# A change to a kernel

A Trainium2 kernel in raw Bass. Each change is traced through the code before it is run; then its result is given, and at the end why.

## The inputs

From the reference program:

~~~python
kernel_name = 'mk_seq_preln_d1_jaxref_r8_e30e4d'
~~~

The reference program's inputs, by name, type and shape:

~~~text
L0_attn_resid_stream: float32 [4, 1024, 128]
L0_attn_attn_mask: int32 [2, 256]
L0_attn_W_q: float32 [16, 128, 64]
L0_attn_W_k: float32 [16, 128, 64]
L0_attn_W_v: float32 [16, 128, 64]
L0_attn_W_o: float32 [16, 64, 128]
L0_attn_b_q: float32 [16, 64]
L0_attn_b_k: float32 [16, 64]
L0_attn_b_v: float32 [16, 64]
L0_attn_b_o: float32 [128]
L0_attn_ln_w: float32 [128]
L0_attn_ln_b: float32 [128]
L0_ffn_enc_W: float32 [128, 256]
L0_ffn_enc_b: float32 [256]
L0_ffn_s2c_W: float32 [256, 64]
L0_ffn_s2c_b: float32 [64]
L0_ffn_rW1: float32 [64, 64]
L0_ffn_rb1: float32 [64]
L0_ffn_rW2: float32 [64, 8]
L0_ffn_rb2: float32 [8]
L0_ffn_We1: float32 [8, 64, 128]
L0_ffn_be1: float32 [8, 128]
L0_ffn_We2: float32 [8, 128, 64]
L0_ffn_be2: float32 [8, 64]
L0_ffn_c2s_W: float32 [64, 256]
L0_ffn_c2s_b: float32 [256]
L0_ffn_dec_W: float32 [256, 128]
L0_ffn_dec_b: float32 [128]
L0_ffn_ln_g: float32 [128]
L0_ffn_ln_b: float32 [128]
~~~

## The kernel

This version passes the check below. Parts that the changes do not touch are left out, as marked.

~~~python
from contextlib import ExitStack
import numpy as np
import concourse.bass as bass
from concourse import mybir
F32 = mybir.dt.float32
F32R = mybir.dt.float32r
ACT = mybir.ActivationFunctionType
ALU = mybir.AluOpType
AXIS_X = mybir.AxisListType.X
P = 128
B, S, D = 4, 1024, 128
NH, DH = 16, 64
HP = NH // 2
STEPS = B * HP
QT = S // P
UNITS = 2 * QT
NT = B * S // P
CH = 512
NC = B * S // CH
TC = CH // P
HID, M, E, EH = 256, 64, 8, 128
HB = HID // P
LOW = 32
EPS = 1e-5
GSTEPS = 14
BIG = 3.0e38
TURNS = 8 + 16
HALF_TURNS = TURNS // 2
def build_program(nc, a, out):
    with ExitStack() as ctx:
        def sb(name, shape, dt=F32):
            return ctx.enter_context(nc.sbuf_tensor(name, shape, dt))
        def sem(name):
            return ctx.enter_context(nc.semaphore(name))
        X = sb("X", [P, NT, D])
        xt_dram = nc.dram_tensor("xt_scratch", (P, B * S), F32, kind="Internal").ap()
        IDENT = sb("IDENT", [P, P])
        MASK = sb("MASK", [P, S])
        WO = sb("WO", [P, HP, D])
        WV = sb("WV", [P, NH, DH])
        BV = sb("BV", [P, NH * DH])
        BO = sb("BO", [P, D])
        BQK = sb("BQK", [P, NH])
        BQKS = [sb(f"BQKS{i}", [P, 2]) for i in range(2)]
        QKSCALE = sb("QKSCALE", [P, 1])
        LNW = sb("LNW", [P, 1])
        LNB = sb("LNB", [P, 1])
        EPST = sb("EPST", [P, 1])
        EPS4 = sb("EPS4", [P, 1])
        WQK = [sb(f"WQK{i}", [P, 2, P]) for i in range(2)]
        XTB = [sb(f"XTB{i}", [P, S]) for i in range(2)]
        RAW = sb("RAW", [P, 2, CH])
        RH = sb("RH", [P, 2, S], F32R)
        RL = sb("RL", [P, 2, S], F32R)
        QS = [sb(f"QS{i}", [P, 2, S], F32R) for i in range(2)]
        KH = [sb(f"KH{i}", [P, 2, S], F32R) for i in range(2)]
        KL = [sb(f"KL{i}", [P, 2, S], F32R) for i in range(2)]
        V = [sb(f"V{i}", [P, QT, P]) for i in range(2)]
        SSB = [sb(f"SSB{i}", [P, S]) for i in range(2)]
        PR = [sb(f"PR{i}", [P, S]) for i in range(4)]
        NM = sb("NM", [P, 2 * UNITS])
        L = sb("L", [P, 2 * UNITS])
        RCP = sb("RCP", [P, 2, 8])
        RX = [sb(f"RX{i}", [P, TC, 2, DH]) for i in range(2)]
        RSB = [sb(f"RSB{i}", [P, CH]) for i in range(2)]
        ZN = [sb(f"ZN{i}", [P, CH]) for i in range(2)]
        PT = [sb("PT0", [P, 2, 4, CH]), sb("PT1", [P, 2, 8, CH])]
        NST = PR[3][:, 0:6 * NT].rearrange("p (t c) -> p t c", c=6)
        NMV = PR[3][:, 6 * NT:8 * NT].rearrange("p (t c) -> p t c", c=2)
        NSD, NRS, NVAR, NSD2, NRS2, NSCALE = (PR[3][:, (8 + i) * NT:(9 + i) * NT] for i in range(6))
        NY = [SSB[b % 2][:, :].rearrange("p (t d) -> p t d", d=D) for b in range(B)]
        XST = [XTB[0][:, :], PR[0][:, :], PR[1][:, :], V[1][:, :, :].rearrange("p t d -> p (t d)")]
        LOWER = sb("LOWER", [P, E, E])
        WE1_RAW = XTB[0][:, :].rearrange("p (e h) -> p e h", e=E)
        W2 = XTB[1][:, 0:E * M].rearrange("p (e m) -> p e m", e=E)
        DECW = XTB[1][:, 512:768].rearrange("p (m d) -> p m d", m=HB)
        C2SW = XTB[1][:, 768:1024]
        wv = WV[:, :, :].rearrange("p h e -> p (h e)")
        ENCW = wv[:, 0:256]
        S2CW = wv[:, 256:512].rearrange("p (m c) -> p m c", m=HB)
        DECB = wv[:, 512:640]
        LNG = wv[:, 640:768]
        LNBB = wv[:, 768:896]
# ... lines 84 to 90 left out
        SPREAD = KL[0][:, 0, :].rearrange("p (e m) -> p e m", e=E)
        GSTACK = KL[0][:, 1, P:P + CH]
        HIGH = KL[0][:, 0, :]
        HIGH1 = KL[0][:, 1, 0:P]
        ONES = BV[:, 128:256]
        FST = BV[:, 256:256 + 6 * NT].rearrange("p (t c) -> p t c", c=6)
        FMV = BV[:, 448:448 + 2 * NT].rearrange("p (t c) -> p t c", c=2)
        FSD, FRS = BV[:, 512:512 + NT], BV[:, 544:544 + NT]
        CH_ = [KH[0][:, i, 0:CH] for i in range(2)]
        CL_ = [KH[0][:, i, CH:S] for i in range(2)]
        tiled = lambda f: f.rearrange("p (t d) -> p t d", d=P)
        YF, YT = tiled(RAW[:, 0, :]), RAW[:, 1, :]
        ET = [RH[:, 0, i * CH:(i + 1) * CH].bitcast(F32) for i in range(2)]
        C32, T1 = (RH[:, 1, i * CH:(i + 1) * CH].bitcast(F32) for i in range(2))
        GP = tiled(RL[:, 0, 0:CH].bitcast(F32))
        small = lambda i, n=TC * E: RL[:, 0, CH + i:CH + i + n].bitcast(F32)
        twice = lambda x: x[:, :, 0:2 * LOW].rearrange("p t (r e) -> p t r e", r=2)[:, :, :, 0:E]
        per = lambda x: x.rearrange("p (t e) -> p t e", e=E)
        LG, LM, EX, PB, RK, G1 = (per(small(32 * i)) for i in range(6))
        MX, SUM, RSUM, GS, RG = (small(192 + 4 * i, TC) for i in range(5))
        GR, EQ = (RL[:, 1, 256 * i:256 * i + TC * E * E].bitcast(F32).rearrange("p (t e f) -> p t e f", e=E, f=E) for i in range(2))
        F = [PT[1][:, i // 8, i % 8, :] for i in range(11)]
        H, GH, O, SMT = F[0:2], F[2:6], F[6], F[7:9]
        DT, DD = tiled(F[10]), tiled(PT[0][:, 0, 0, :])
        NRM, PRO, OUT = tiled(SSB[0][:, 0:CH]), tiled(SSB[0][:, CH:S]), tiled(SSB[1][:, 0:CH])
        ST2, MV2, SD2, RS2 = (sb("ST2", [P, TC, 6]), sb("MV2", [P, TC, 2]), sb("SD2", [P, TC]), sb("RS2", [P, TC]))
        SP_ = [ctx.enter_context(nc.psum_tensor(f"SPS{i}", [P, S], F32)) for i in range(2)]
        TB = [ctx.enter_context(nc.psum_tensor(f"TB{i}", [P, CH], F32)) for i in range(2)]
        Z = ctx.enter_context(nc.psum_tensor("Z", [P, CH], F32))
        MB = ctx.enter_context(nc.psum_tensor("MB", [P, CH], F32))
        GB = [SP_[0][:, 0:CH], SP_[0][:, CH:S]]
        A0, A1 = SP_[1][:, 0:CH], SP_[1][:, CH:S]
        const_loaded = sem("const_loaded"); bqk_loaded = sem("bqk_loaded")
        x_loaded = [sem(f"x_loaded{b}") for b in range(B)]
        scale_set = sem("scale_set")
        mask_step = sem("mask_step")
        pool_const = sem("pool_const")
        ln_loaded = sem("ln_loaded")
        ln_stats = sem("ln_stats"); ln_aggr = sem("ln_aggr"); ln_sd = sem("ln_sd"); ln_step = sem("ln_step")
        ln_y = sem("ln_y")
        xt_turned = sem("xt_turned"); xt_ready = sem("xt_ready"); bo_added = sem("bo_added")
        xt_stored = [sem(f"xt_stored{b}") for b in range(B)]
        staged = [sem(f"staged{i}") for i in range(2)]
        qks_ready = [sem(f"qks_ready{i}") for i in range(2)]
        qks_first = [sem(f"qks_first{c}") for c in range(2)]
        qk_filled = sem("qk_filled"); qk_evac = sem("qk_evac")
        v_filled = sem("v_filled"); v_evac = sem("v_evac")
        rounded = sem("rounded"); split_done = sem("split_done")
        s_filled = sem("s_filled"); s_masked = sem("s_masked"); exp_done = sem("exp_done")
        t_filled = sem("t_filled"); t_copied_act = sem("t_copied_act"); t_copied_dve = sem("t_copied_dve")
        pv_done = sem("pv_done"); zn_done = sem("zn_done")
        rcp_done = sem("rcp_done"); rx_ready = sem("rx_ready")
        r_filled = sem("r_filled"); r_evac = sem("r_evac")
        out_filled = sem("out_filled"); out_evac = sem("out_evac")
        f_loaded = sem("f_loaded"); f_high = sem("f_high"); f_weights = sem("f_weights"); zeroed = sem("zeroed")
        f_sums = sem("f_sums"); f_biases = sem("f_biases")
        f_stats = sem("f_stats"); f_aggr = sem("f_aggr"); f_sd = sem("f_sd"); f_rs = sem("f_rs")
        f_centred = sem("f_centred"); f_y = sem("f_y")
        f_turned = sem("f_turned"); f_yt = sem("f_yt"); f_enc = sem("f_enc"); f_et = sem("f_et")
        f_s2c = sem("f_s2c"); f_c32 = sem("f_c32"); f_cl = sem("f_cl")
        f_r1 = sem("f_r1"); f_t1 = sem("f_t1"); f_lg = sem("f_lg"); gate_step = sem("gate_step"); f_ex = sem("f_ex")
        f_gates = sem("f_gates"); f_gt = sem("f_gt"); f_ghigh = sem("f_ghigh"); f_glow = sem("f_glow"); f_spread = sem("f_spread")
        f_h = sem("f_h"); f_g = sem("f_g"); f_relu = sem("f_relu"); f_gh = sem("f_gh"); f_w2 = sem("f_w2"); f_o = sem("f_o")
        f_c2s = sem("f_c2s"); f_smt = sem("f_smt"); f_dec = sem("f_dec")
        f_d = sem("f_d"); f_dt = sem("f_dt")
        g_stats = sem("g_stats"); g_aggr = sem("g_aggr"); g_sd = sem("g_sd"); g_rs = sem("g_rs"); g_y = sem("g_y")
        nrm_free = sem("nrm_free"); f_shifted = sem("f_shifted"); f_out = sem("f_out"); stored = sem("stored")
        lower_set = sem("lower_set")
        def wait(eng, s, value):
            if not isinstance(value, int) or value > 0:
                eng.wait_ge(s, value)
        block = ctx.enter_context(nc.Block())
        def each_step(eng, body):
            body(0, 0, 0, True, False)
            with eng.Fori(0, STEPS // 2 - 1) as j:
                body(j * 2 + 1, j, 1, False, False)
                body(j * 2 + 2, j + 1, 0, False, False)
            body(STEPS - 1, STEPS // 2 - 1, 1, False, True)
        FNORM = (slice(0, NT - QT), slice(NT - QT, NT))
        NORM_TILES = (slice(0, QT), slice(QT, NT))
        ZN0 = 1
        G6, G7 = 3, 4
        VALUES_0 = {15: (0, 1)}
        PREV_VALUES = {0: [(0, (2, 3))], 4: [(1, (0, 1, 2))], 7: [(1, (3, 4, 5))], 10: [(1, (6, 7))]}
        def turns_of(n):
            t = n // 2
            if n < 8:
                return [(n, 0, t + 1)]
            return [(8 + 2 * (n - 8), 0, 4), (9 + 2 * (n - 8), 4, t - 3)]
        def each_chunk(eng, body):
            body(0, 0, True, False)
            with eng.Fori(0, NC // 2 - 1) as j:
                body(j * 2 + 1, 1, False, False)
                body(j * 2 + 2, 0, False, False)
            body(NC - 1, 1, False, True)
        def spread_count(par, half):
            return (half + (1 if par else 0)) * 96
        def staged_count(par, half):
            return (half + 1) * 64 - (32 if par == 0 else 0)
        FFN_LOADS = 27
        def stage(sp, it, par):
            pair = it % HP
            b = (it // HP) % B
            sp.dma_start(WQK[par][:, :, 0:DH], a["W_q"][bass.ds(pair * 2, 2), :, :].rearrange("h d e -> d h e")).then_inc(staged[par], 16)
            sp.dma_start(WQK[par][:, :, DH:P], a["W_k"][bass.ds(pair * 2, 2), :, :].rearrange("h d e -> d h e")).then_inc(staged[par], 16)
            if not (isinstance(it, int) and it == 0):
                sp.dma_start(BQKS[par][:, :], BQK[:, bass.ds(pair * 2, 2)]).then_inc(staged[par], 16)
                sp.dma_start(XTB[par][:, :], xt_dram[:, bass.ds(b * S, S)]).then_inc(staged[par], 16)
        def spread(sp, it, par):
            sp.wait_ge(split_done, (it + 1) * 4)
            sp.nop(nofuse=True)
            wait(sp, s_filled, (it - 1) * UNITS)
            for dst, src in spread_pairs(par):
                sp.dma_start(dst.bitcast(F32), src.bitcast(F32)).then_inc(qks_ready[par], 16)
        def spread_pairs(par):
            lo, hi = slice(0, DH), slice(DH, P)
            return ((QS[par][lo], RH[lo]), (QS[par][hi], RL[lo]),
                    (KH[par][lo], RH[hi]), (KH[par][hi], RH[hi]),
                    (KL[par][lo], RL[hi]), (KL[par][hi], RL[hi]))
        @block.sync
        def _(sp):
            x_tiles = a["x"].rearrange("b (t p) d -> p (b t) d", p=P)
            def load_x(b):
                sp.dma_start(X[:, b * QT:(b + 1) * QT, :], x_tiles[:, b * QT:(b + 1) * QT, :]).then_inc(x_loaded[b], 16)
            load_x(0)
            sp.dma_start(LNW[:, :], a["ln_w"].rearrange("(d o) -> d o", o=1)).then_inc(ln_loaded, 16)
            sp.dma_start(LNB[:, :], a["ln_b"].rearrange("(d o) -> d o", o=1)).then_inc(ln_loaded, 16)
            sp.dma_start(BQK[0:DH, :], a["b_q"].rearrange("h e -> e h"), allow_slow_non_contiguous=True).then_inc(bqk_loaded, 16)
            sp.dma_start(BQK[DH:P, :], a["b_k"].rearrange("h e -> e h"), allow_slow_non_contiguous=True).then_inc(bqk_loaded, 16)
            stage(sp, 0, 0)
            load_x(1)
            sp.dma_start(WV[:, :, :], a["W_v"].rearrange("h d e -> d h e")).then_inc(const_loaded, 16)
            sp.dma_start(BV[:, :], a["b_v"].rearrange("h e -> (h e)").partition_broadcast(P)).then_inc(const_loaded, 16)
            sp.dma_start(BO[:, :], a["b_o"].partition_broadcast(P)).then_inc(const_loaded, 16)
            load_x(2)
            load_x(3)
            sp.dma_start(WO[:, :, :], a["W_o"].rearrange("(p h) e d -> (h e) p d", h=2)).then_inc(const_loaded, 16)
            def store_xt(b):
                sp.wait_ge(xt_ready, 2 * b + 2)
                sp.dma_start(xt_dram[:, b * S:(b + 1) * S], XST[b]).then_inc(xt_stored[b], 16)
# ... lines 231 to 243 left out
            def body(it, half, par, first, last):
                if not last:
                    sp.wait_ge(v_filled, (it + 1) * 2)
                    stage(sp, it + 2, par)
                    spread(sp, it + 1, 1 - par)
# ... lines 249 to 252 left out
            sp.wait_ge(zeroed, 1)
            col = lambda x: x.rearrange("(o p) -> p o", o=1)
            n = 0
            for dst, src in [(WE1_RAW[r], a["We1"].rearrange("e m h -> m e h")) for r in (slice(0, M), slice(M, P))] + \
# ... lines 257 to 274 left out
            def store(c):
                sp.wait_ge(f_out, c + 1)
                sp.dma_start(out_tiles[:, bass.ds(c * TC, TC), :], OUT).then_inc(stored, 16)
# ... lines 278 to 280 left out
        def expand(gp, it, g):
            gp.wait_ge(rcp_done, it * 2 + g + 1)
            wait(gp, r_filled, it * 2 + (1 if g else -1))
            gp.nop(nofuse=True)
            gp.tensor_copy(RX[g][:, :, :, :], RCP[:, g, :].rearrange("p (t h) -> p t h", h=2).unsqueeze(3).broadcast_to([P, TC, 2, DH])).then_inc(rx_ready, 1)
# ... lines 286 to 301 left out
        def _(gp):
# ... lines 303 to 318 left out
            for b in range(B):
                gp.wait_ge(ln_y, 2 * b + 2)
                gp.tensor_tensor(X[:, b * QT:(b + 1) * QT, :], X[:, b * QT:(b + 1) * QT, :],
                                 BO[:, :].unsqueeze(1).broadcast_to([P, QT, D]), ALU.add).then_inc(bo_added, 1)
            def body(it, half, par, first, last):
                if not last:
                    split(gp, it + 1, half, par, (0, 1))
                if not first:
                    expand(gp, it - 1, 1)
                if not last:
                    split(gp, it + 1, half, par, (2, 3))
                expand(gp, it, 0)
            each_step(gp, body)
            def norm_in(c, k):
                wait(gp, f_turned, k)
                gp.tensor_tensor(YF, X[:, bass.ds(c * TC, TC), :],
                                 FMV[:, bass.ds(c * TC, TC), 0:1].broadcast_to([P, TC, D]), ALU.subtract).then_inc(f_centred, 1)
                gp.wait_ge(f_centred, k + 1)
                gp.tensor_tensor(YF, YF, FRS[:, bass.ds(c * TC, TC)].unsqueeze(2).broadcast_to([P, TC, D]), ALU.mult).then_inc(f_y, 1)
            def finish(c):
                gp.wait_ge(g_y, c + 1)
                gp.tensor_tensor(PRO, NRM, LNG.unsqueeze(1).broadcast_to([P, TC, D]), ALU.mult).then_inc(nrm_free, 1)
                gp.wait_ge(nrm_free, c + 2)
                gp.tensor_tensor(OUT, PRO, LNBB.unsqueeze(1).broadcast_to([P, TC, D]), ALU.add).then_inc(f_shifted, 1)
                gp.wait_ge(f_shifted, c + 1)
                gp.tensor_tensor(OUT, OUT, X[:, bass.ds(c * TC, TC), :], ALU.add).then_inc(f_out, 1)
                gp.wait_ge(stored, (c + 1) * 16)
# ... lines 346 to 354 left out
            def chunk(c, par, first, last):
                if not last:
                    norm_in((c + 2) % NC, c + 2)
                if first:
                    gp.wait_ge(f_rs, 2)
                else:
                    finish(c - 1)
            each_chunk(gp, chunk)
            finish(NC - 1)
        def pe_qk(pe, par, s, bank=MB):
            h, c = s % 2, s // 2
            pe.matmul(bank[:, :], WQK[par][:, h, :], XTB[par][:, c * CH:(c + 1) * CH], start=True, stop=True).then_inc(qk_filled, 1)
        def pe_v(pe, it, par, s, bank=MB):
            for k in range(TC):
                t = s * TC + k
                last = pe.matmul(bank[:, k * P:(k + 1) * P], XTB[par][:, t * P:(t + 1) * P],
                                 WV[:, bass.ds((it % HP) * 2, 2), :].rearrange("p h e -> p (h e)"), start=True, stop=True)
            last.then_inc(v_filled, 1)
        def pe_scores(pe, it, par, n):
            t, h = n // 2, n % 2
            w = (t + 1) * P
            for c0 in range(0, w, CH):
                wc = max(min(CH, w - c0), 256)
                pe.matmul(SP_[n % 2][:, c0:c0 + wc], QS[par][:, h, t * P:(t + 1) * P], KH[par][:, h, c0:c0 + wc], start=True, stop=False)
                last = pe.matmul(SP_[n % 2][:, c0:c0 + wc], QS[par][:, h, t * P:(t + 1) * P], KL[par][:, h, c0:c0 + wc], start=False, stop=True)
            last.then_inc(s_filled, 1)
        def pe_turn(pe, it, n):
            pe.wait_ge(exp_done, it * UNITS + n + 1)
            for idx, j0, nb in turns_of(n):
                wait(pe, t_copied_act if idx % 2 == 0 else t_copied_dve, it * HALF_TURNS + idx // 2)
                for k in range(nb):
                    last = pe.transpose(TB[idx % 2][:, k * P:(k + 1) * P], PR[n % 4][:, (j0 + k) * P:(j0 + k + 1) * P], IDENT[:, :])
                last.then_inc(t_filled, 1)
        def pe_values(pe, it, par, g, j):
            if j == 0:
                done = it * HALF_TURNS + (4 if g == 0 else HALF_TURNS)
                pe.wait_ge(t_copied_act, done)
                pe.wait_ge(t_copied_dve, done)
                pe.wait_ge(v_evac, (it + 1) * 2)
                wait(pe, zn_done, it * 2 + g)
            off = (j - g * TC) * P if j >= g * TC else 0
            nj = (g + 1) * TC
            for h in range(2):
                last = pe.matmul(Z[h * DH:(h + 1) * DH, off:CH], V[par][:, j, h * DH:(h + 1) * DH], PT[g][:, h, j, off:CH],
                                 start=(j == 0), stop=(j == nj - 1))
            if j == nj - 1:
                last.then_inc(pv_done, 1)
        def pe_spread_sums(pe, it, g):
            pe.wait_ge(rx_ready, it * 2 + g + 1)
            for i in range(TC):
                last = pe.transpose(MB[:, i * P:(i + 1) * P], RX[g][:, i, :, :].rearrange("p h e -> p (h e)"), IDENT[:, :])
            last.then_inc(r_filled, 1)
        def pe_out(pe, it, g):
            pe.wait_ge(zn_done, it * 2 + g + 1)
            for i in range(TC):
                last = pe.matmul(MB[:, i * P:(i + 1) * P], ZN[g][:, i * P:(i + 1) * P],
                                 WO[:, bass.ds(it % HP, 1), :].rearrange("p o d -> p (o d)"), start=True, stop=True)
            last.then_inc(out_filled, 1)
        def pe_slot(pe, it, half, par, first, last, n):
# ... lines 414 to 457 left out
            for g, js in PREV_VALUES.get(n, ()):
                if not first:
                    for j in js:
                        pe_values(pe, it - 1, 1 - par, g, j)
            for j in VALUES_0.get(n, ()):
                pe_values(pe, it, par, 0, j)
        def pe_norm_turn(pe, k):
            pe.wait_ge(f_y, k + 1)
            wait(pe, f_t1, k)
            for i in range(TC):
                last = pe.transpose(A0[:, i * P:(i + 1) * P], YF[:, i, :], IDENT[:, :])
            last.then_inc(f_turned, 1)
        def pe_encode(pe, c):
            pe.wait_ge(f_yt, c + 1)
            wait(pe, gate_step, c * GSTEPS - GSTEPS + 1)
            for m, bank in ((0, A1), (1, A0)):
                pe.matmul(bank, ENCW[:, m * P:(m + 1) * P], YT, start=True, stop=True).then_inc(f_enc, 1)
        def pe_cont(pe, c):
            pe.wait_ge(f_et, c * 2 + 2)
            for m in range(HB):
                last = pe.matmul(A1, S2CW[:, m, :], ET[m], start=(m == 0), stop=(m == HB - 1))
            last.then_inc(f_s2c, 1)
        def pe_router(pe, c, par):
            pe.wait_ge(f_cl, c + 1)
            pe.matmul(A0, RW1, CH_[par], start=True, stop=False)
            pe.matmul(A0, RW1, CL_[par], start=False, stop=True).then_inc(f_r1, 1)
        def pe_logits(pe, c):
            pe.wait_ge(f_t1, c + 1)
            for k in range(TC):
                last = pe.matmul(A1[:, k * E:(k + 1) * E], T1[:, k * P:(k + 1) * P], RW2, start=True, stop=True)
            last.then_inc(f_lg, 1)
        def pe_gate_turn(pe, c):
            pe.wait_ge(f_gates, c + 1)
            wait(pe, f_gh, c * E - 1)
            for k in range(TC):
                last = pe.transpose(GB[0][:, k * P:(k + 1) * P], GP[:, k, :], IDENT[:, :])
            last.then_inc(f_gt, 1)
        def pe_hidden(pe, c, par, e):
            wait(pe, f_relu, c * E + e - 1)
            pe.matmul(TB[e % 2][:, :], WE1[:, e, :], CH_[par], start=True, stop=False)
            pe.matmul(TB[e % 2][:, :], WE1[:, e, :], CL_[par], start=False, stop=True).then_inc(f_h, 1)
        def pe_gates(pe, c, e):
            if e == 0:
                pe.wait_ge(f_glow, c + 1)
            wait(pe, f_gh, c * E + e - 1)
            pe.matmul(GB[e % 2], SPREAD[0:2 * LOW, e, :], GSTACK[0:2 * LOW], start=True, stop=True).then_inc(f_g, 1)
        def pe_experts(pe, c, p):
            pe.wait_ge(f_gh, c * E + 2 * p + 2)
            if p == 0:
                wait(pe, f_o, c)
            for e in (2 * p, 2 * p + 1):
                last = pe.matmul(Z[(e % 2) * M:(e % 2 + 1) * M, :], W2[:, e, :], GH[e % 4], start=(p == 0), stop=(e == E - 1))
            if p == E // 2 - 1:
                for be2 in (BE2H, BE2L):
                    last = pe.matmul(Z[0:M, :], be2[0:2 * LOW], GSTACK[0:2 * LOW], start=False, stop=be2 is BE2L)
            last.then_inc(f_w2, 1)
        def pe_c2s(pe, c, m, bank=MB):
            if m == 0:
                pe.wait_ge(f_o, c + 1)
            elif bank is MB:
                pe.wait_ge(f_smt, c * 2 + 1)
            pe.matmul(bank[:, :], C2SW[:, m * P:(m + 1) * P], O, start=True, stop=True).then_inc(f_c2s, 1)
        def pe_decode(pe, c):
            pe.wait_ge(f_smt, c * 2 + 2)
            for k in range(TC):
                for m in range(HB):
                    last = pe.matmul(MB[:, k * P:(k + 1) * P], SMT[m][:, k * P:(k + 1) * P], DECW[:, m, :], start=(m == 0), stop=(m == HB - 1))
            last.then_inc(f_dec, 1)
        @block.tensor
        def _(pe):
            pe.wait_ge(pool_const, 1)
            def turn_norm(b):
                for r in range(2):
                    pe.wait_ge(ln_y, 2 * b + r + 1)
                    if b >= 2:
                        pe.wait_ge(xt_ready, 2 * (b - 2) + r + 1)
                    for k in range(r * TC, (r + 1) * TC):
                        last = pe.transpose(SP_[b % 2][:, k * P:(k + 1) * P], NY[b][:, k, :], IDENT[:, :])
                    last.then_inc(xt_turned, 1)
            turn_norm(0)
            pe.wait_ge(staged[0], 32)
            for s in range(4):
                pe.wait_ge(xt_ready, 1 + s // 2)
                if s >= 2:
                    pe.wait_ge(rounded, s - 1)
                pe_qk(pe, 0, s, (MB, Z)[s % 2])
            pe.wait_ge(const_loaded, 16 * 4)
            pe.wait_ge(rounded, 4)
            pe_v(pe, 0, 0, 0)
            pe_v(pe, 0, 0, 1, Z)
            turn_norm(1)
            turn_norm(2)
            turn_norm(3)
            pe.wait_ge(xt_ready, 2 * B)
            def body(it, half, par, first, last):
                for n in range(UNITS):
                    pe_slot(pe, it, half, par, first, last, n)
            each_step(pe, body)
            it, par = STEPS - 1, 1
            pe_turn(pe, it, UNITS - 3)
            pe_values(pe, it, par, 0, 2)
            pe_values(pe, it, par, 0, 3)
            pe.wait_ge(s_masked, STEPS * UNITS)
            pe.wait_ge(f_weights, 7)
            pe.matmul(GB[0][:, 0:D], ONES, DECW[:, 0, :], start=True, stop=False)
            pe.matmul(GB[0][:, 0:D], ONES, DECW[:, 1, :], start=False, stop=True)
            pe.matmul(GB[0][:, D:D + 8], S2CW[:, 0, :], ONES[:, 0:8], start=True, stop=False)
            pe.matmul(GB[0][:, D:D + 8], S2CW[:, 1, :], ONES[:, 0:8], start=False, stop=True).then_inc(f_sums, 1)
            pe_norm_turn(pe, 0)
            pe_turn(pe, it, UNITS - 2)
            pe_encode(pe, 0)
            pe_turn(pe, it, UNITS - 1)
            pe.wait_ge(r_evac, STEPS * 2 - 1)
            pe_out(pe, it, 0)
            for j in range(QT // 2):
                pe_values(pe, it, par, 1, j)
            pe_cont(pe, 0)
            for j in range(QT // 2, QT):
                pe_values(pe, it, par, 1, j)
            pe.wait_ge(out_evac, STEPS * 2 - 1)
            pe_spread_sums(pe, STEPS - 1, 1)
            pe_router(pe, 0, 0)
            pe.wait_ge(r_evac, STEPS * 2)
            pe_out(pe, it, 1)
            pe_logits(pe, 0)
            pe_norm_turn(pe, 1)
            pe.wait_ge(t_copied_act, STEPS * HALF_TURNS)
            pe.wait_ge(t_copied_dve, STEPS * HALF_TURNS)
            pe.wait_ge(out_evac, STEPS * 2)
            pe.wait_ge(f_biases, 2)
            pe.wait_ge(f_spread, 1)
            def chunk(c, par, first, last):
                for e in (0, 1):
                    pe_hidden(pe, c, par, e)
                if not first:
                    pe_c2s(pe, c - 1, 0)
                pe_gate_turn(pe, c)
                if not last:
                    pe_encode(pe, c + 1)
                if not first:
                    pe_c2s(pe, c - 1, 1)
                for e in (0, 1):
                    pe_gates(pe, c, e)
                for e in (2, 3):
                    pe_hidden(pe, c, par, e)
                if not last:
                    pe_cont(pe, c + 1)
                for e in (2, 3):
                    pe_gates(pe, c, e)
                pe_experts(pe, c, 0)
                if not first:
                    pe_decode(pe, c - 1)
                for e in (4, 5):
                    pe_hidden(pe, c, par, e)
                if not last:
                    pe_router(pe, c + 1, 1 - par)
                for e in (4, 5):
                    pe_gates(pe, c, e)
                pe_experts(pe, c, 1)
                if not last:
                    pe_logits(pe, c + 1)
                for e in (6, 7):
                    pe_hidden(pe, c, par, e)
                for e in (6, 7):
                    pe_gates(pe, c, e)
                pe_experts(pe, c, 2)
                if not last:
                    pe_norm_turn(pe, c + 2)
                pe_experts(pe, c, 3)
            each_chunk(pe, chunk)
            pe_c2s(pe, NC - 1, 0)
            pe_c2s(pe, NC - 1, 1, A0)
            pe_decode(pe, NC - 1)
        def copy_turn(eng, which, it, n):
            t, h = n // 2, n % 2
            g, tq = t // TC, t % TC
            for idx, j0, nb in turns_of(n):
                if idx % 2 == which:
                    eng.wait_ge(t_filled, it * TURNS + idx + 1)
                    dst = PT[g][:, h, j0:j0 + nb, tq * P:(tq + 1) * P]
                    src = TB[idx % 2][:, 0:nb * P].rearrange("p (j q) -> p j q", q=P)
                    if which == 0:
                        eng.activation(dst, src, ACT.Copy).then_inc(t_copied_act, 1)
                    else:
                        eng.tensor_copy(dst, src).then_inc(t_copied_dve, 1)
        def dve_reciprocal(v, it, g, par):
            v.wait_ge(exp_done, it * UNITS + 8 * g + 8)
            wait(v, rx_ready, it * 2 + (1 if g else -1))
            c0 = par * UNITS + g * 8
            v.reciprocal(RCP[:, g, :], L[:, c0:c0 + 8]).then_inc(rcp_done, 1)
        def dve_zn(v, it, g):
            v.wait_ge(pv_done, it * 2 + g + 1)
            v.wait_ge(r_evac, it * 2 + g + 1)
            v.tensor_tensor(ZN[g][:, :], Z[:, :], RSB[g][:, :], ALU.mult).then_inc(zn_done, 1)
        def dve_out(v, it, g):
            v.wait_ge(out_filled, it * 2 + g + 1)
            xs = X[:, bass.ds((it // HP) * QT + g * TC, TC), :]
            v.tensor_tensor(xs, xs, MB[:, :].rearrange("p (t d) -> p t d", d=D), ALU.add).then_inc(out_evac, 1)
        def dve_v(v, it, par, s, bank=MB):
            v.wait_ge(v_filled, it * 2 + s + 1)
            wait(v, pv_done, (it - 1) * 2)
            v.tensor_tensor(V[par][:, s * TC:(s + 1) * TC, :], bank[:, :].rearrange("p (t d) -> p t d", d=P),
                            BV[:, bass.ds((it % HP) * P, P)].unsqueeze(1).broadcast_to([P, TC, P]), ALU.add).then_inc(v_evac, 1)
        def dve_prepare(v, n):
            if n == 0:
                v.wait_ge(f_high, 2)
                v.tensor_tensor(QS[0][M:P, 0, :], XTB[0][M:P, :], HIGH[M:P].bitcast(F32), ALU.subtract).then_inc(f_weights, 1)
            if n == 1:
                v.wait_ge(f_high, 4)
                v.tensor_tensor(RW1[M:P], RW1_RAW[M:P], HIGH1[M:P].bitcast(F32), ALU.subtract).then_inc(f_weights, 1)
                v.tensor_copy(BE2H[0:2 * LOW], BE2[0:2 * LOW]).then_inc(f_high, 1)
                v.wait_ge(f_high, 5)
                v.tensor_tensor(BE2L[0:2 * LOW], BE2[0:2 * LOW], BE2H[0:2 * LOW].bitcast(F32), ALU.subtract).then_inc(f_weights, 1)
                for w in (ENCB, C2SB, S2CW, DECW):
                    v.tensor_scalar(w, w, 0.5, None, ALU.mult).then_inc(f_weights, 1)
        def dve_biases(v):
            v.wait_ge(f_sums, 1)
            v.tensor_tensor(DECB, DECB, GB[0][:, 0:D], ALU.add).then_inc(f_biases, 1)
            v.tensor_tensor(S2CB, S2CB, GB[0][:, D:D + 1], ALU.add).then_inc(f_biases, 1)
        def f_norm_stats(v, tiles):
            for t in tiles:
                v.bn_stats(FST[:, t, :], X[:, t, :]).then_inc(f_stats, 1)
            for t in tiles:
                v.wait_ge(f_stats, t + 1)
                v.bn_aggr(FMV[:, t, :], FST[:, t, :]).then_inc(f_aggr, 1)
        def f_norm_scale(v, i):
            v.wait_ge(f_sd, i + 1)
            v.reciprocal(FRS[:, FNORM[i]], FSD[:, FNORM[i]]).then_inc(f_rs, 1)
        def dve_slot(v, it, half, par, first, last, n):
            w = (n // 2 + 1) * P
            v.wait_ge(s_filled, it * UNITS + n + 1)
            wait(v, exp_done, it * UNITS + n - 1)
            v.nop(nofuse=True)
            v.tensor_tensor_reduce(out=SSB[n % 2][:, 0:w], in0=SP_[n % 2][:, 0:w], in1=MASK[:, S - w:S], scale=1.0, scalar=BIG,
                                   op0=ALU.add, op1=ALU.min, accum_out=NM[:, par * UNITS + n:par * UNITS + n + 1]).then_inc(s_masked, 1)
            if not first:
                if n == ZN0:
                    dve_zn(v, it - 1, 0)
                if n == 1:
                    dve_reciprocal(v, it - 1, 1, 1 - par)
                if n == 5:
                    v.wait_ge(bo_added, B)
                    dve_out(v, it - 1, 0)
                if n == 11:
                    dve_zn(v, it - 1, 1)
                if n == 13:
                    dve_out(v, it - 1, 1)
            if n == 9:
                dve_reciprocal(v, it, 0, par)
            if n == 14 and first:
                v.wait_ge(xt_stored[B - 1], 16)
            if n in (14, 15) and not last:
                dve_v(v, it + 1, 1 - par, n - 14)
            if last and n == 0:
                v.wait_ge(v_evac, STEPS * 2)
                v.memset(BV[:, 0:P], 0.0).then_inc(zeroed, 1)
                v.memset(ONES, 1.0).then_inc(zeroed, 1)
                v.wait_ge(qks_ready[1], spread_count(1, half))
                v.memset(GP, 0.0).then_inc(zeroed, 1)
            if last and n in (12, 14):
                dve_prepare(v, (n - 12) // 2)
            if last and n == 15:
                f_norm_scale(v, 0)
            if n >= 3:
                copy_turn(v, 1, it, n - 3)
            elif not first:
                copy_turn(v, 1, it - 1, UNITS + n - 3)
            if last and 1 <= n <= 8:
                if n == 1:
                    v.wait_ge(out_evac, (STEPS - QT) * 2)
                f_norm_stats(v, range(3 * n - 3, 3 * n))
        def gates_1(v, c):
            v.wait_ge(f_lg, c + 1)
            s = c * GSTEPS
            v.tensor_tensor(LG, per(A1[:, 0:TC * E]), RB2.unsqueeze(1).broadcast_to([P, TC, E]), ALU.add).then_inc(gate_step, 1)
            v.wait_ge(gate_step, s + 1)
            v.tensor_reduce(MX, LG, AXIS_X, ALU.max).then_inc(gate_step, 1)
            v.wait_ge(gate_step, s + 2)
            v.tensor_tensor(LM, LG, MX.unsqueeze(2).broadcast_to([P, TC, E]), ALU.subtract).then_inc(gate_step, 1)
        def gates_2(v, c, beside=()):
            s = c * GSTEPS + 3
            beside = dict(beside)
            over = lambda x: x.unsqueeze(2).broadcast_to([P, TC, E])
            first = PB.unsqueeze(3).broadcast_to([P, TC, E, E])
            other = PB.unsqueeze(2).broadcast_to([P, TC, E, E])
            def step(op, n):
                op.then_inc(gate_step, 1)
                if n in beside:
                    beside[n]()
                v.wait_ge(gate_step, s + n)
            v.wait_ge(f_ex, c + 1)
            step(v.tensor_reduce(SUM, EX, AXIS_X, ALU.add), 1)
            step(v.reciprocal(RSUM, SUM), 2)
            step(v.tensor_tensor(PB, EX, over(RSUM), ALU.mult), 3)
            step(v.tensor_tensor(EQ, other, first, ALU.is_equal), 4)
            step(v.tensor_tensor(EQ, EQ, LOWER[:, :, :].unsqueeze(1).broadcast_to([P, TC, E, E]), ALU.mult), 5)
            step(v.tensor_tensor(GR, other, first, ALU.is_gt), 6)
            step(v.tensor_tensor(GR, GR, EQ, ALU.add), 7)
            step(v.tensor_reduce(RK, GR, AXIS_X, ALU.add), 8)
            step(v.scalar_tensor_tensor(G1, RK, 1.5, PB, ALU.is_lt, ALU.mult), 9)
            step(v.tensor_reduce(GS, G1, AXIS_X, ALU.add), 10)
            step(v.reciprocal(RG, GS), 11)
            wait(v, f_gt, c)
            v.tensor_tensor(twice(GP), G1.unsqueeze(2).broadcast_to([P, TC, 2, E]),
                            RG.unsqueeze(2).unsqueeze(3).broadcast_to([P, TC, 2, E]), ALU.mult).then_inc(f_gates, 1)
        def dve_gates_low(v, c):
            low = slice(LOW, 2 * LOW)
            v.wait_ge(f_ghigh, c + 1)
            v.tensor_tensor(GSTACK[low], GB[0][low], GSTACK[low].bitcast(F32), ALU.subtract).then_inc(f_glow, 1)
        def dve_low(v, c, par):
            v.wait_ge(f_c32, c * 2 + 2)
            v.tensor_tensor(CL_[par], C32, CH_[par].bitcast(F32), ALU.subtract).then_inc(f_cl, 1)
        def dve_gate(v, c, e):
            v.wait_ge(f_relu, c * E + e + 1)
            v.wait_ge(f_g, c * E + e + 1)
            wait(v, f_w2, c * 4 + e // 2 - 1)
            v.tensor_tensor(GH[e % 4], H[e % 2], GB[e % 2], ALU.mult).then_inc(f_gh, 1)
        def dve_decoded(v, c):
            v.wait_ge(f_dec, c + 1)
            v.tensor_tensor(DD, tiled(MB[:, :]), DECB.unsqueeze(1).broadcast_to([P, TC, D]), ALU.add).then_inc(f_d, 1)
        def dve_out_stats(v, c):
            v.wait_ge(f_dt, c + 1)
            for k in range(TC):
                v.bn_stats(ST2[:, k, :], DT[:, k, :]).then_inc(g_stats, 1)
            for k in range(TC):
                v.wait_ge(g_stats, c * TC + k + 1)
                v.nop(nofuse=True)
                v.bn_aggr(MV2[:, k, :], ST2[:, k, :]).then_inc(g_aggr, 1)
        def dve_out_norm(v, c):
            v.wait_ge(g_sd, c + 1)
            v.reciprocal(RS2[:, :], SD2[:, :]).then_inc(g_rs, 1)
            v.wait_ge(g_rs, c + 1)
            v.wait_ge(nrm_free, c + 1)
            for k in range(TC):
                last = v.tensor_scalar(NRM[:, k, :], DT[:, k, :], MV2[:, k, 0:1], RS2[:, k:k + 1], ALU.subtract, ALU.mult)
            last.then_inc(g_y, 1)
        @block.vector
        def _(v):
            v.memset(QKSCALE[0:DH, :], -(DH ** -0.5)).then_inc(scale_set, 1)
            v.memset(QKSCALE[DH:P, :], 1.0).then_inc(scale_set, 1)
            v.memset(EPST[:, :], EPS).then_inc(scale_set, 1)
            v.memset(EPS4[:, :], 4 * EPS).then_inc(scale_set, 1)
            def norm_stats(b):
                v.wait_ge(x_loaded[b], 16)
                for k in range(b * QT, (b + 1) * QT):
                    v.bn_stats(NST[:, k, :], X[:, k, :]).then_inc(ln_stats, 1)
                for k in range(b * QT, (b + 1) * QT):
                    v.wait_ge(ln_stats, k + 1)
                    v.bn_aggr(NMV[:, k, :], NST[:, k, :]).then_inc(ln_aggr, 1)
            def norm_scale(i, t):
                def step(op, n):
                    op.then_inc(ln_step, 1)
                    v.wait_ge(ln_step, i * 5 + n)
                v.wait_ge(ln_sd, 2 * i + 1)
                step(v.reciprocal(NRS[:, t], NSD[:, t]), 1)
                step(v.tensor_tensor(NVAR[:, t], NMV[:, t, 1], NRS[:, t], ALU.mult), 2)
                v.tensor_tensor(NVAR[:, t], NVAR[:, t], NRS[:, t], ALU.mult).then_inc(ln_step, 1)
                v.wait_ge(ln_sd, 2 * i + 2)
                step(v.reciprocal(NRS2[:, t], NSD2[:, t]), 4)
                step(v.tensor_tensor(NSCALE[:, t], NRS[:, t], NRS2[:, t], ALU.mult), 5)
            def norm_apply(b):
                if b >= 2:
                    v.wait_ge(xt_turned, 2 * (b - 1))
                for k in range(QT):
                    t = b * QT + k
                    op = v.tensor_scalar(NY[b][:, k, :], X[:, t, :], NMV[:, t, 0:1], NSCALE[:, t:t + 1], ALU.subtract, ALU.mult)
                    if k % TC == TC - 1:
                        op.then_inc(ln_y, 1)
            norm_stats(0)
            norm_scale(0, NORM_TILES[0])
            norm_apply(0)
            for b in range(1, B):
                norm_stats(b)
            norm_scale(1, NORM_TILES[1])
            v.wait_ge(const_loaded, 16 * 4)
            norm_apply(1)
            dve_v(v, 0, 0, 0)
            dve_v(v, 0, 0, 1, Z)
            norm_apply(2)
            norm_apply(3)
            v.wait_ge(pool_const, 2)
            def body(it, half, par, first, last):
                for n in range(UNITS):
                    dve_slot(v, it, half, par, first, last, n)
            each_step(v, body)
            it = STEPS - 1
            dve_zn(v, it, 0)
            for n in range(3):
                copy_turn(v, 1, it, UNITS + n - 3)
            dve_reciprocal(v, it, 1, 1)
            dve_out(v, it, 0)
            dve_biases(v)
            v.wait_ge(out_evac, STEPS * 2 - 1)
            f_norm_stats(v, range(NT - QT, NT - TC))
            v.wait_ge(zeroed, 3)
            dve_low(v, 0, 0)
            dve_zn(v, it, 1)
            dve_out(v, it, 1)
            gates_1(v, 0)
            gates_2(v, 0)
            def chunk(c, par, first, last):
                dve_gates_low(v, c)
                for e in range(4):
                    dve_gate(v, c, e)
                if not last:
                    dve_low(v, c + 1, 1 - par)
                if not first:
                    dve_decoded(v, c - 1)
                dve_gate(v, c, 4)
                dve_gate(v, c, 5)
                if first:
                    v.wait_ge(out_evac, STEPS * 2)
                    f_norm_stats(v, range(NT - TC, NT))
                else:
                    dve_out_stats(v, c - 1)
                if not last:
                    gates_1(v, c + 1)
                    gates_2(v, c + 1, [(G6, lambda: dve_gate(v, c, 6)), (G7, lambda: dve_gate(v, c, 7))])
                else:
                    dve_gate(v, c, 6)
                    dve_gate(v, c, 7)
                if first:
                    f_norm_scale(v, 1)
                else:
                    dve_out_norm(v, c - 1)
            each_chunk(v, chunk)
            dve_decoded(v, NC - 1)
            dve_out_stats(v, NC - 1)
            dve_out_norm(v, NC - 1)
        def act_qk(act, it, s, bias, bank=MB):
            h, c = s % 2, s // 2
            act.wait_ge(qk_filled, it * 4 + s + 1)
            wait(act, split_done, it * 4 + s - 1)
            act.activation(RAW[:, s % 2, :], bank[:, :], ACT.Identity, bias=bias[:, h:h + 1], scale=QKSCALE[:, 0:1]).then_inc(qk_evac, 1)
        def act_sums(act, it, g):
            act.wait_ge(r_filled, it * 2 + g + 1)
            wait(act, zn_done, it * 2 + (1 if g else -1))
            act.activation(RSB[g][:, :], MB[:, :], ACT.Copy).then_inc(r_evac, 1)
        def weight_halves(act, r):
            act.wait_ge(f_loaded, FFN_LOADS * 16)
            raw, high, stack = ((XTB[0][:, :], HIGH, QS[0][:, 0, :]), (RW1_RAW, HIGH1, RW1))[r // 2]
            if r % 2 == 0:
                act.activation(high, raw, ACT.Copy).then_inc(f_high, 1)
            else:
                act.activation(stack[0:M], raw[0:M], ACT.Copy).then_inc(f_high, 1)
        def f_deviations(act, i):
            act.wait_ge(f_aggr, FNORM[i].stop)
            act.activation(FSD[:, FNORM[i]], FMV[:, FNORM[i], 1], ACT.Sqrt, bias=EPST[:, 0:1]).then_inc(f_sd, 1)
        def act_slot(act, it, half, par, first, last, n):
            if n < 4 and not last:
                act_qk(act, it + 1, n, BQKS[1 - par])
            if n == 7 and not first:
                act_sums(act, it - 1, 1)
            if n == 12:
                act_sums(act, it, 0)
            if last and 9 <= n <= 11:
                weight_halves(act, n - 9)
            if last and n == 12:
                weight_halves(act, 3)
            if last and n == 14:
                f_deviations(act, 0)
            if n >= 3:
                copy_turn(act, 0, it, n - 3)
            elif not first:
                copy_turn(act, 0, it - 1, UNITS + n - 3)
            w = (n // 2 + 1) * P
            col = par * UNITS + n
            act.wait_ge(s_masked, it * UNITS + n + 1)
            if n >= 4:
                act.wait_ge(t_filled, it * TURNS + turns_of(n - 4)[-1][0] + 1)
            elif not first:
                act.wait_ge(t_filled, (it - 1) * TURNS + turns_of(UNITS + n - 4)[-1][0] + 1)
            act.activation(PR[n % 4][:, 0:w], SSB[n % 2][:, 0:w], ACT.Exp, bias=NM[:, col:col + 1], scale=-1.0,
                           accum_out=L[:, col:col + 1]).then_inc(exp_done, 1)
        @block.scalar
        def _(act):
            act.wait_ge(scale_set, 4)
            def norm_deviations(i, t):
                act.wait_ge(ln_aggr, t.stop)
                act.activation(NSD[:, t], NMV[:, t, 1], ACT.Sqrt, bias=EPST[:, 0:1]).then_inc(ln_sd, 1)
                act.wait_ge(ln_step, i * 5 + 3)
                act.activation(NSD2[:, t], NVAR[:, t], ACT.Sqrt, bias=EPST[:, 0:1]).then_inc(ln_sd, 1)
            def norm_out(b):
                for r in range(2):
                    act.wait_ge(xt_turned, 2 * b + r + 1)
                    act.activation(XST[b][:, r * CH:(r + 1) * CH], SP_[b % 2][:, r * CH:(r + 1) * CH], ACT.Identity,
                                   bias=LNB[:, 0:1], scale=LNW[:, 0:1]).then_inc(xt_ready, 1)
# ... lines 945 to 951 left out
                               bias=BQK[:, s % 2:s % 2 + 1], scale=QKSCALE[:, 0:1]).then_inc(rounded, 1)
                if s == 1:
                    norm_deviations(1, NORM_TILES[1])
            for b in range(1, B):
                norm_out(b)
            act.wait_ge(xt_stored[1], 16)
            act.wait_ge(xt_stored[2], 16)
            def body(it, half, par, first, last):
                for n in range(UNITS):
                    act_slot(act, it, half, par, first, last, n)
            each_step(act, body)
            it = STEPS - 1
            copy_turn(act, 0, it, UNITS - 3)
            def turned(k):
                act.wait_ge(f_turned, k + 1)
                act.activation(YT, A0, ACT.Copy).then_inc(f_yt, 1)
            def encoded(c):
                for m, bank in ((0, A1), (1, A0)):
                    act.wait_ge(f_enc, c * 2 + m + 1)
                    act.activation(ET[m], bank, ACT.Tanh, bias=ENCB[:, m:m + 1], scale=0.5).then_inc(f_et, 1)
            def cont(c, par):
                act.wait_ge(f_s2c, c + 1)
                wait(act, f_cl, c)
                act.activation(C32, A1, ACT.Identity, bias=S2CB).then_inc(f_c32, 1)
                act.activation(CH_[par], A1, ACT.Identity, bias=S2CB).then_inc(f_c32, 1)
            def routed(c):
                act.wait_ge(f_r1, c + 1)
                act.activation(T1, A0, ACT.Tanh, bias=RB1).then_inc(f_t1, 1)
            def exps(c):
                act.wait_ge(gate_step, c * GSTEPS + 3)
                act.activation(EX, LM, ACT.Exp).then_inc(f_ex, 1)
            def gates_high(c):
                act.wait_ge(f_gt, c + 1)
                act.activation(GSTACK[0:2 * LOW], GB[0][0:2 * LOW], ACT.Copy).then_inc(f_ghigh, 1)
            def hidden(c, e):
                act.wait_ge(f_h, c * E + e + 1)
                wait(act, f_gh, c * E + e - 1)
                act.activation(H[e % 2], TB[e % 2][:, :], ACT.Relu, bias=BE1[:, e:e + 1]).then_inc(f_relu, 1)
            def experts(c):
                act.wait_ge(f_w2, c * 4 + 4)
                act.activation(O, Z[:, :], ACT.Copy).then_inc(f_o, 1)
            def out_hidden(c, m, bank=MB):
                act.wait_ge(f_c2s, c * 2 + m + 1)
                act.activation(SMT[m], bank[:, :], ACT.Tanh, bias=C2SB[:, m:m + 1], scale=0.5).then_inc(f_smt, 1)
            def decoded(c):
                act.wait_ge(f_d, c + 1)
                act.activation(DT, DD, ACT.Tanh, scale=0.5).then_inc(f_dt, 1)
            def out_deviation(c):
                act.wait_ge(g_aggr, (c + 1) * TC)
                act.activation(SD2[:, :], MV2[:, :, 1], ACT.Sqrt, bias=EPS4[:, 0:1]).then_inc(g_sd, 1)
            act.wait_ge(f_weights, 7)
            turned(0)
            copy_turn(act, 0, it, UNITS - 2)
            copy_turn(act, 0, it, UNITS - 1)
            encoded(0)
            act.wait_ge(f_biases, 2)
            cont(0, 0)
            act_sums(act, it, 1)
            routed(0)
            turned(1)
            exps(0)
            def chunk(c, par, first, last):
                hidden(c, 0)
                hidden(c, 1)
                if not first:
                    out_hidden(c - 1, 0)
                gates_high(c)
                if not last:
                    encoded(c + 1)
                if not first:
                    out_hidden(c - 1, 1)
                hidden(c, 2)
                hidden(c, 3)
                if not last:
                    cont(c + 1, 1 - par)
                hidden(c, 4)
                hidden(c, 5)
                if not first:
                    decoded(c - 1)
                if not last:
                    routed(c + 1)
                hidden(c, 6)
                if not last:
                    exps(c + 1)
                hidden(c, 7)
                if first:
                    f_deviations(act, 1)
                else:
                    out_deviation(c - 1)
                if not last:
                    turned(c + 2)
                experts(c)
            each_chunk(act, chunk)
            out_hidden(NC - 1, 0)
            out_hidden(NC - 1, 1, A0)
            decoded(NC - 1)
            out_deviation(NC - 1)
_NAMES = {
    "x": "L0_attn_resid_stream", "W_q": "L0_attn_W_q", "W_k": "L0_attn_W_k", "W_v": "L0_attn_W_v", "W_o": "L0_attn_W_o",
    "b_q": "L0_attn_b_q", "b_k": "L0_attn_b_k", "b_v": "L0_attn_b_v", "b_o": "L0_attn_b_o", "ln_w": "L0_attn_ln_w",
    "ln_b": "L0_attn_ln_b", "enc_W": "L0_ffn_enc_W", "enc_b": "L0_ffn_enc_b", "s2c_W": "L0_ffn_s2c_W", "s2c_b": "L0_ffn_s2c_b",
    "rW1": "L0_ffn_rW1", "rb1": "L0_ffn_rb1", "rW2": "L0_ffn_rW2", "rb2": "L0_ffn_rb2", "We1": "L0_ffn_We1", "be1": "L0_ffn_be1",
    "We2": "L0_ffn_We2", "be2": "L0_ffn_be2", "c2s_W": "L0_ffn_c2s_W", "c2s_b": "L0_ffn_c2s_b", "dec_W": "L0_ffn_dec_W",
    "dec_b": "L0_ffn_dec_b", "ln_g": "L0_ffn_ln_g", "ln_b2": "L0_ffn_ln_b",
}
def kernel(**inputs):
    import concourse.bacc as bacc
    from concourse.bass_utils import run_bass_kernel_spmd
    nc = bacc.Bacc("TRN2", target_bir_lowering=False, num_devices=1)
    arrays, args = {}, {}
    for short, name in _NAMES.items():
        arr = np.ascontiguousarray(inputs[name])
        arrays[f"in_{short}"] = arr
        args[short] = nc.dram_tensor(f"in_{short}", arr.shape, mybir.dt.from_np(arr.dtype), kind="ExternalInput").ap()
    out = nc.dram_tensor("out_x", (B, S, D), F32, kind="ExternalOutput").ap()
    build_program(nc, args, out)
    r = run_bass_kernel_spmd(nc, [arrays], core_ids=[0])
    return r.results[0]["out_x"]
~~~

## The check

Each version is built for the chip and then run in the instruction-level simulator with its race detector on. The run must end, and the outputs must be finite and agree with the reference within bounds. A version can fail by a data race, a semaphore race, a deadlock, NaN or inf, wrong values, a read of memory that it has not written, or a refusal by the build. The simulator fills memory that was never written with NaN and refuses most reads of bytes that still belong to an earlier tile.

## Change 1, to the kernel above

~~~diff
--- before.py
+++ after.py
@@ -169,7 +169,7 @@
         FNORM = (slice(0, NT - QT), slice(NT - QT, NT))
         NORM_TILES = (slice(0, QT), slice(QT, NT))
         ZN0 = 1
-        G6, G7 = 3, 4
+        ZA, ZB = 4, 9
         VALUES_0 = {15: (0, 1)}
         PREV_VALUES = {0: [(0, (2, 3))], 4: [(1, (0, 1, 2))], 7: [(1, (3, 4, 5))], 10: [(1, (6, 7))]}
         def turns_of(n):
@@ -569,18 +569,20 @@
             pe_turn(pe, it, UNITS - 1)
             pe.wait_ge(r_evac, STEPS * 2 - 1)
             pe_out(pe, it, 0)
-            for j in range(QT // 2):
+            for j in (0, 1):
                 pe_values(pe, it, par, 1, j)
             pe_cont(pe, 0)
-            for j in range(QT // 2, QT):
+            for j in (2, 3, 4):
                 pe_values(pe, it, par, 1, j)
+            pe_router(pe, 0, 0)
+            for j in (5, 6, 7):
+                pe_values(pe, it, par, 1, j)
+            pe_logits(pe, 0)
             pe.wait_ge(out_evac, STEPS * 2 - 1)
             pe_spread_sums(pe, STEPS - 1, 1)
-            pe_router(pe, 0, 0)
+            pe_norm_turn(pe, 1)
             pe.wait_ge(r_evac, STEPS * 2)
             pe_out(pe, it, 1)
-            pe_logits(pe, 0)
-            pe_norm_turn(pe, 1)
             pe.wait_ge(t_copied_act, STEPS * HALF_TURNS)
             pe.wait_ge(t_copied_dve, STEPS * HALF_TURNS)
             pe.wait_ge(out_evac, STEPS * 2)
@@ -734,9 +736,8 @@
             v.tensor_reduce(MX, LG, AXIS_X, ALU.max).then_inc(gate_step, 1)
             v.wait_ge(gate_step, s + 2)
             v.tensor_tensor(LM, LG, MX.unsqueeze(2).broadcast_to([P, TC, E]), ALU.subtract).then_inc(gate_step, 1)
-        def gates_2(v, c, beside=()):
+        def gates_2(v, c, beside):
             s = c * GSTEPS + 3
-            beside = dict(beside)
             over = lambda x: x.unsqueeze(2).broadcast_to([P, TC, E])
             first = PB.unsqueeze(3).broadcast_to([P, TC, E, E])
             other = PB.unsqueeze(2).broadcast_to([P, TC, E, E])
@@ -851,10 +852,8 @@
             f_norm_stats(v, range(NT - QT, NT - TC))
             v.wait_ge(zeroed, 3)
             dve_low(v, 0, 0)
-            dve_zn(v, it, 1)
-            dve_out(v, it, 1)
             gates_1(v, 0)
-            gates_2(v, 0)
+            gates_2(v, 0, {ZA: lambda: dve_zn(v, it, 1), ZB: lambda: dve_out(v, it, 1)})
             def chunk(c, par, first, last):
                 dve_gates_low(v, c)
                 for e in range(4):
@@ -872,7 +871,7 @@
                     dve_out_stats(v, c - 1)
                 if not last:
                     gates_1(v, c + 1)
-                    gates_2(v, c + 1, [(G6, lambda: dve_gate(v, c, 6)), (G7, lambda: dve_gate(v, c, 7))])
+                    gates_2(v, c + 1, {1: lambda: dve_gate(v, c, 6), 2: lambda: dve_gate(v, c, 7)})
                 else:
                     dve_gate(v, c, 6)
                     dve_gate(v, c, 7)
@@ -1006,10 +1005,10 @@
             encoded(0)
             act.wait_ge(f_biases, 2)
             cont(0, 0)
+            routed(0)
+            exps(0)
             act_sums(act, it, 1)
-            routed(0)
             turned(1)
-            exps(0)
             def chunk(c, par, first, last):
                 hidden(c, 0)
                 hidden(c, 1)
~~~

### Trace

1. The hunks, in order.
 - `G6, G7 = 3, 4` becomes `ZA, ZB = 4, 9`: build-time constants only.
 - PE tail: group-1 values (bank Z) are split 0-1, 2-4, 5-7. `pe_router` (A0) and `pe_logits` (A1) move among them. `pe_norm_turn(pe, 1)` (A0) moves between `pe_spread_sums` and the last `pe_out` (both MB).
 - `gates_2` takes `beside` as a dict.
 - DVE tail: `dve_zn(v, it, 1)` and `dve_out(v, it, 1)` move inside `gates_2(v, 0)`, at steps 4 and 9.
 - Chunk loop: gates 6 and 7 move from steps 3 and 4 to 1 and 2.
 - ACT tail: `routed(0)` and `exps(0)` move before `act_sums(act, it, 1)`; `turned(1)` is now last.

2. Names. Is G6 or G7 still used anywhere printed? Its only printed use was the call now rewritten with 1 and 2. `gates_2` has two callers and both pass a dict, so `n in beside` and `beside[n]()` work with the required argument. The lambdas run during the call, so `it` (STEPS-1) and `c` hold the intended values. No new buffer or operand form appears.

3. Values coverage. (0,1), (2,3,4), (5,6,7) gives all of j=0..7. `start` falls at j=0, and `stop` and `pv_done` at j=7. Foreign matmuls now sit inside the open Z group, with `start=True` into A0 and A1. The Trainium skill's PSUM page says such a start clears bits only in the bank it writes, by quadrant. Z, A0 and A1 are separate 2 KiB banks (A0 and A1 are the halves of the 4 KiB SPS1), so Z's partial sums keep their bits.

4. A0, write by write.
 - Encode's m=1 writes A0; `encoded(0)` reads it and raises `f_et` to 2. `pe_cont` waits `f_et >= 2`, and the router follows it on PE.
 - The router writes A0; `routed(0)` waits `f_r1 >= 1`, reads and raises `f_t1` to 1.
 - `pe_norm_turn(pe, 1)` has `wait(pe, f_t1, k)` with k=1, so the transpose starts after that read. `turned(1)` waits `f_turned >= 2`. A0 is ordered throughout.

5. A1. `pe_cont` writes it, and ACT's two Identity reads raise `f_c32` to 2. `dve_low` waits 2 and raises `f_cl`. The router waits `f_cl >= 1`, then the logits wait `f_t1 >= 1` and overwrite A1. Both reads are finished by then. DVE reads A1 after `f_lg >= 1`. The next PE write to A1, `pe_encode(1)`, waits `gate_step >= 14-14+1 = 1`, that read's own increment. During the DVE read PE may write A0 or MB, which are different banks.

6. MB. `dve_out(it, 0)` reads it and raises `out_evac` to STEPS*2-1, which is waited before the spread sums. `act_sums` reads after `r_filled` = STEPS*2 and raises `r_evac` to STEPS*2, waited before `pe_out(it, 1)`. `dve_out(it, 1)` waits `out_filled` = STEPS*2. PE waits `out_evac >= STEPS*2` before the chunks, so the first `pe_c2s` into MB is covered.

7. Does the new nesting make a cycle? DVE by hand:
 - `gates_1(0)` waits `f_lg` 1, which needs `f_t1` 1 from `routed(0)`. That needs only the router, now ahead of the spread sums. With the old ACT order `routed` would stand behind `act_sums`, but the ACT hunk moves it too.
 - `gates_2` waits `f_ex` 1. `exps(0)` waits `gate_step >= 3`, which `gates_1` supplies, and precedes `act_sums`.
 - At step 4, `dve_zn(it, 1)` waits `pv_done` 2*STEPS (j=7, before the logits on PE) and `r_evac` 2*STEPS. The latter needs `act_sums`, hence the spread sums, hence `rx_ready` 2*STEPS from Pool's expand. That expand needs `rcp_done` from `dve_reciprocal(v, it, 1, 1)`, issued earlier on DVE.
 - At step 9, `dve_out(it, 1)` needs `pe_out(it, 1)`, hence `zn_done` 2*STEPS from step 4 and `r_evac`. Between them on PE stands `pe_norm_turn(1)`, needing `f_y` 2.

8. Who raises `f_y` to 2? Pool's `norm_in` for chunk 1: it waits `f_turned` 1, reads X tiles 4-7, and needs FRS tiles 0-23 from `f_norm_scale(v, 0)`, done in the last step's slot 15. None of these needs the last zn or out. The call is in left-out lines 346-354; the printed `norm_in` body waits on nothing later than the first transpose. No cycle shows.

9. Earlier values: `pe_values` at j=0 waits both t_copied totals, fed by DVE and ACT copies issued before `dve_low` and `cont(0)`. `pe_cont` after j=1 waits `f_et` 2, from `encoded(0)`, which follows ACT's last copies. `f_biases` 2 comes from `dve_biases`, before `gates_1` on DVE, and needs only `f_sums`. This stretch does not block.

10. Buffers reused earlier than before. Gate scratch lies in RL. DVE waited `qks_ready[1]` in slot 0 of the last step, after the last spread DMAs read RL. T1 and C32 lie in RH, covered by those same spreads; `cont(0)` has not moved, and `routed(0)` runs behind it. H and GH lie in PT[1], still read by values 2-7, but the first write to H needs `f_h` 1, whose matmul follows all values on PE. The scratch used meanwhile is not in PT[1].

11. The moved zn: it reads Z and RSB[1] under `pv_done` and `r_evac` and writes ZN[1]. The previous reader, `pe_out(it-1, 1)`, was waited for by `dve_out` in slot 13. Z's next writer is `pe_experts(0, 0)`, long after PE's `zn_done` wait. X tiles 28-31 are written by `dve_out` and read by the last stats only after `out_evac >= STEPS*2`.

12. Chunk loop, gates 6 and 7 at steps 1 and 2. Gate 6 waits `f_relu` and `f_g` at 8c+7, and `f_w2` at 4c+2. `hidden(c, 6)` precedes `exps(c+1)` on ACT; it waits `f_h` 8c+7 and, of the gates, needs only `f_gh` 8c+5. Gate 7 needs `hidden(c, 7)` (`f_gh` 8c+6, from the already issued gate 5) and `pe_gates` 7 (the same count). Its `f_w2` value is 7//2-1=2, again 4c+2: experts p=0 and p=1, which free GH[2] and GH[3]. For c=0, a middle c and c=6 only the offset changes; c=7 takes the else branch. Every RAW step still has its `v.wait_ge(gate_step, s + n)`, and 14 increments per chunk remain.

13. Semaphore sources: gate_step, zn_done and out_evac come from DVE alone, f_t1 and r_evac from ACT alone. The reorder adds no second incrementing engine, so no wait can be met by a foreign increment.

14. Weighing: no fault is found. The riskiest new access is the transpose into A0 by `pe_norm_turn(1)`, placed ahead of `pe_out`; `wait(pe, f_t1, k)` closes it. What remains uncertain is the hidden Pool lines feeding `f_y`. The forecast is a pass.

Verdict before the run: it passes the check (chance of passing: 90 in 100).

### Result

The version passed the check.

## Why change 1 passed

A near version deadlocked:

~~~text
DeadlockException: Deadlock detected!
simulate(): machine quiescent with 20 timeline(s) still parked — deadlock:
  Core 0: DVE waits for ACT, ACT waits for PE, PE waits for DVE.
  The program has branches, so an instruction said to be still to come may never run.
  Core 0: DVE is stuck at I-3402 (TensorTensor, kernel.py:766): f_ghigh (Sem174) is 1 and must be >= 2. ACT I-4521 (Activation, kernel.py:985) would add 1, but comes 13 instructions after I-4488, where ACT is stuck; 2 more instructions would add to it.
[cut]
~~~

From that version to this one (the hunks that bear on the fault; 4 others are left out):

~~~diff
--- before.py
+++ after.py
@@ -170,5 +170,5 @@
         NORM_TILES = (slice(0, QT), slice(QT, NT))
         ZN0 = 1
-        G6, G7 = 0, 1
+        ZA, ZB = 4, 9
         VALUES_0 = {15: (0, 1)}
         PREV_VALUES = {0: [(0, (2, 3))], 4: [(1, (0, 1, 2))], 7: [(1, (3, 4, 5))], 10: [(1, (6, 7))]}
@@ -873,5 +872,5 @@
                 if not last:
                     gates_1(v, c + 1)
-                    gates_2(v, c + 1, [(G6, lambda: dve_gate(v, c, 6)), (G7, lambda: dve_gate(v, c, 7))])
+                    gates_2(v, c + 1, {1: lambda: dve_gate(v, c, 6), 2: lambda: dve_gate(v, c, 7)})
                 else:
                     dve_gate(v, c, 6)
~~~

`gates_2` runs a lambda only through `if n in beside: beside[n]()`, and `n` takes the values 1 to 11. The change hangs four pieces of work on those keys: `ZA, ZB = 4, 9`, and 1 and 2 in the chunk loop. All four lie in range, so each gate, `dve_zn` and `dve_out` is issued once. That rule comes from the code.

The near version had `G6, G7 = 0, 1`. Key 0 never matches, so in every chunk but the last `dve_gate(v, c, 6)` is not emitted while gate 7 is. In chunk 0 `f_gh` then ends at 7. `pe_experts(pe, c, 3)` waits for 8, so `f_w2` stays at 3 and `experts(0)` on ACT, which waits for 4, likely is the stuck I-4488. ACT never reaches `gates_high(1)`, and DVE parks in `dve_gates_low` with `f_ghigh` 1 of 2, as the message says. The cycle printed (DVE, ACT, PE) matches.

The kernel before this change was protected by `G6, G7 = 3, 4`.

The moved tail keeps its order by waits: the transpose into A0 by `wait(pe, f_t1, k)`, and `dve_zn` by `pv_done` and `r_evac`. `routed(0)` must now precede `act_sums`, as `pe_logits(pe, 0)`, which waits for its `f_t1`, stands on PE before the `pe_spread_sums` that `act_sums` waits for.

On a chip. No chip run of this version is shown, and a pass in the simulator leaves that open.

The trace in hindsight. The forecast was right. Step 12 decided the point on which the near version failed: with gates 6 and 7 at steps 1 and 2 both are issued, and its counts recompute (8c+7, 4c+2, 14 `gate_step` increments). It did not state that the keys must lie in 1 to 11. Step 7 closed the tail's order of waits. Step 8 rested on the left-out Pool lines that call `norm_in`, and step 7 on the unprinted tail call of `expand`; the pass settles, for the simulator, that both arrive.

To carry over. When work is hung on numbered steps of a helper through a lookup, check that every key is a number the helper really passes: a key outside the range drops the work silently, and its missing increment shows up as a deadlock elsewhere.
